# A change to a kernel

A Trainium2 kernel in raw Bass. Each change is traced through the code before it is run; then its result is given, and at the end why.

## The inputs

From the reference program:

~~~python
kernel_name = 'mk_decoder_postln_d2_seqx_r4_977c6f'
~~~

The reference program's inputs, by name, type and shape:

~~~text
x: float32 [8, 256, 512]
ctx_1024: float32 [8, 256, 256]
fside_BxSx2_0: float32 [8, 256, 2]
mask_BxS2_bf1: bool [8, 256]
L0_attn_Wq: float32 [512, 2048]
L0_attn_Wk: float32 [512, 512]
L0_attn_Wv: float32 [512, 512]
L0_attn_Wo: float32 [2048, 512]
L0_xattn_Wq: float32 [512, 2048]
L0_xattn_Wk: float32 [256, 1024]
L0_xattn_Wv: float32 [256, 1024]
L0_xattn_Wo: float32 [2048, 512]
L0_ffn_gate_w: float32 [8, 512]
L0_ffn_W: float32 [512, 512]
L0_ffn_atoms: float32 [64, 4096]
L0_ffn_expert_atom_weights: float32 [8, 64]
L0_ffn_importance: float32 [8, 4096]
L0_ffn_mask_idx: int32 [4096]
L1_attn_Wq: float32 [512, 512]
L1_attn_Wk: float32 [512, 128]
L1_attn_Wv: float32 [512, 128]
L1_attn_Wo: float32 [512, 512]
L1_xattn_Wq: float32 [512, 512]
L1_xattn_Wkv: float32 [256, 1024]
L1_xattn_Wout: float32 [512, 512]
L1_xattn_bout: float32 [512]
L1_ffn_SU_ug: float32 [512]
L1_ffn_SU_dp: float32 [2048]
L1_ffn_Wscale_ug: float32 [4096]
L1_ffn_Wscale_dp: float32 [512]
L1_ffn_W_up: float32 [2048, 512]
L1_ffn_W_gate: float32 [2048, 512]
L1_ffn_W_down: float32 [512, 2048]
~~~

## The kernel

This version passes the check below. Parts that the changes do not touch are left out, as marked.

~~~python
import numpy as np
import concourse.bass as bass
from concourse import mybir
from contextlib import ExitStack
FP32 = mybir.dt.float32
INT32 = mybir.dt.int32
FP32R = mybir.dt.float32r
BF16 = mybir.dt.bfloat16
ALU = mybir.AluOpType
ACT = mybir.ActivationFunctionType
AX = mybir.AxisListType
P = 128
BATCH, SEQ, DIM = 8, 256, 512
TILES = SEQ // P
NTILE = BATCH * TILES
DC = DIM // P
# ... lines 17 to 19 left out
HW = 16
SETS = NSPARSE // P
LOW = -1e30
FLOOR = -3e38
EPS = 1e-5
C_ID, C_OWN, C_BAND, C_CAUSAL, C_HAD, C_NHAD, C_COS, C_SIN, C_FREQ, C_RANK, C_BEFORE, C_SPARE, C_OWN_T, C_SLOT = (
    0, 128, 256, 512, 768, 896, 1024, 1056, 1088, 1096, 1112, 1240, 1241, 1369)
C_COLS = C_SLOT + 2 * NTILE + EXPERTS
def constants():
# ... lines 29 to 31 left out
    own = np.where(i[None, :] <= i[:, None], 0.0, LOW)
    prev = np.where(i[None, :] > i[:, None], 0.0, LOW)
    c[:, C_OWN:C_OWN + P] = own
    c[:, C_BAND:C_BAND + P] = prev
    c[:, C_BAND + P:C_BAND + 2 * P] = own
    c[:, C_CAUSAL + P:C_CAUSAL + 2 * P] = own
# ... lines 38 to 53 left out
    c[:, C_OWN_T:C_OWN_T + P] = own.T
# ... lines 55 to 57 left out
class Chip:
    def __init__(self, nc, ctx):
        sb = lambda name, shape, dt=FP32: ctx.enter_context(nc.sbuf_tensor(name, shape, dt))
        self.nc = nc
        self.x = sb("x_all", [P, NTILE + TILES, DIM])
        self.const = sb("const", [P, C_COLS])
        self.ident = self.const[:, C_ID:C_ID + P]
# ... lines 65 to 72 left out
        sb = lambda name, shape: ctx.enter_context(self.nc.sbuf_tensor(f"{name}_{tag}", shape, FP32))
# ... lines 74 to 113 left out
STAGE_UNITS = 8
# ... lines 115 to 118 left out
class WideWeights:
    KINDS = ("wk", "wv", "wq", "wo")
    def __init__(self, nc, ctx, self_drams, cross_drams):
        sb = lambda name, shape, dt=FP32: ctx.enter_context(nc.sbuf_tensor(f"{name}_w", shape, dt))
        self.drams = (self_drams, cross_drams)
        self.hi, self.lo = {}, {}
        for kind, shape in (("wk", [P, 512]), ("wv", [P, 512]), ("wq", [P, HEADS_OF_UNIT, DC, P]), ("wo", [P, HEADS_OF_UNIT, DIM])):
# ... lines 126 to 132 left out
        wo = lambda u: [("wo", u, h) for h in range(4)]
        wq = lambda u: [("wq", u, h) for h in range(4)]
        self.first = [("wk", 0, 0), ("wv", 0, 0)] + wq(0)
        self.pieces = list(self.first)
        for u in range(UNITS):
            n = u + 1
            if n < STAGE_UNITS:
                self.pieces += [("wk", n, 0)] + wo(u) + [("wv", n, 0)] + wq(n)
            elif n < UNITS:
                self.pieces += wo(u) + [("wk", n, 0)] + wq(n)[0:3] + [("wv", n, 0)] + wq(n)[3:]
            else:
                self.pieces += wo(u)
# ... lines 145 to 149 left out
    def load(self, sp, n):
# ... lines 151 to 153 left out
        wq, wk, wv, wo = self.drams[u // STAGE_UNITS]
        of_stage = u % 4
        to = self.staging[:, n % STAGED, :]
        if kind in ("wk", "wv"):
            dram = wk if kind == "wk" else wv
# ... lines 159 to 162 left out
        elif kind == "wq":
            at = (4 * of_stage + h) * P
            src = wq.rearrange("(c p) n -> p c n", p=P)[:, :, at:at + P]
            to = to.rearrange("p (c n) -> p c n", c=DC)
        else:
            at = (4 * of_stage + h) * P
            src = wo[at:at + P, :]
        sp.dma_start(to, src).then_inc(self.staged[n % STAGED], 16)
    def divide(self, pool, n):
# ... lines 172 to 175 left out
        if kind == "wq":
            hi, lo = (a[:, h, :, :].rearrange("p c n -> p (c n)") for a in (hi, lo))
        elif kind == "wo":
# ... lines 179 to 184 left out
def attention_wide(nc, chip, w, table, ctx_hi, ctx_dram, mask_dram):
    HALF_ITEMS = ITEMS_WIDE // 2
    cross = lambda i: i >= HALF_ITEMS
# ... lines 188 to 196 left out
    for i in range(ITEMS_WIDE):
        base = 8 * (i - 1)
        if i % 8 < 2:
            if cross(i):
                for k, at in enumerate((0, 1)):
                    put(base + at, ("c", i, k))
            for k, at in enumerate((4, 5, 6, 7) if cross(i) else (0, 1, 4, 5)):
                put(base + at, ("x", i, k))
# ... lines 205 to 217 left out
    sb = lambda name, shape, dt=FP32: c.enter_context(nc.sbuf_tensor(f"{name}_w", shape, dt))
# ... lines 219 to 234 left out
    with c:
        s = {n: c.enter_context(nc.semaphore(f"{n}_w")) for n in (
            "mask_loaded", "ctx_loaded", "maskcol_ready", "ctx_masked", "bias_ready",
            "side_ready", "side_hi", "side_lo", "q_ready", "q_hi", "q_lo",
            "scores_ready", "masked", "exp_ready", "probs_ready", "probsT_ready", "probsT_hi", "probsT_lo",
# ... lines 240 to 264 left out
        def _(sp):
# ... lines 266 to 268 left out
            def load_context(b):
                if b >= 2:
                    sp.wait_ge(s["side_ready"], nth["c", item_of_pair(b // 2 - 1), b % 2])
                sp.dma_start(ctx_sb[:, b % 2, :, :], ctx_dram[b, :, :].rearrange("(t p) d -> p t d", p=P))\
                  .then_inc(s["ctx_loaded"], 16)
            for n in range(first_pieces, len(w.pieces)):
                kind, u, h = w.pieces[n]
                w.load(sp, n)
                if kind == "wq" and 1 <= u <= 5:
                    table.clear_rows(sp, 4 * (u - 1) + h)
                if (kind, h) == ("wq", 0) and u in CONTEXT_AT:
# ... lines 280 to 282 left out
                    for q in range(2):
                        load_context(2 * CONTEXT_AT.index(u) + q)
            sp.wait_ge(s["norm_ready"], 8)
        @block.gpsimd
        def _(pool):
            for n in range(first_pieces, len(w.pieces)):
                kind, u, h = w.pieces[n]
                if u >= 1:
                    i = 2 * u - 1
                    if kind == "wk":
                        pool.wait_ge(s["side_ready"], nth["k", i, 1])
                    elif kind == "wv":
                        pool.wait_ge(s["side_ready"], nth["v", i, 1])
                    elif kind == "wq":
# ... lines 297 to 300 left out
                if kind == "wq" and 1 <= u <= 4:
                    at = 2 * (4 * (u - 1) + h)
                    table.add_sets(pool, range(at, at + 2))
                if (kind, h) == ("wq", 1) and u in CONTEXT_AT:
# ... lines 305 to 313 left out
        def _(pe):
            def products(to, pairs):
                for n, (a, b) in enumerate(pairs):
                    last = pe.matmul(to, a, b, start=(n == 0), stop=(n == len(pairs) - 1), skip_group_check=True)
# ... lines 318 to 322 left out
            def side_use(t, what):
# ... lines 324 to 341 left out
                elif kind == "k":
                    pe.wait_ge(w.split["wk"], unit_of(i) + 1)
                    if cross(i):
                        weight = [lambda cc, a=a: a[:, cc * 2 * P + k * P:cc * 2 * P + (k + 1) * P] for a in (w.hi["wk"], w.lo["wk"])]
                        moving = [lambda cc, a=a: a[:, par, cc, :] for a in (ctx_hi, ctx_lo)]
                        last = products(b[:, :], thrice(weight, moving, CC))
                    else:
                        weight = [lambda cc, a=a: a[:, cc * P:(cc + 1) * P] for a in (w.hi["wk"], w.lo["wk"])]
                        moving = [lambda cc, a=a: a[:, par, cc, k * SEQ:(k + 1) * SEQ] for a in (x_hi, x_lo)]
                        last = products(b[:, 0:SEQ], thrice(weight, moving, DC))
                else:
                    pe.wait_ge(w.split["wv"], unit_of(i) + 1)
                    source, chunks = ((ctx_hi, ctx_lo), CC) if cross(i) else ((x_hi, x_lo), DC)
                    width, at = (2 * P, k * P) if cross(i) else (P, 0)
                    moving = [lambda cc, a=a: a[:, cc * width + at:cc * width + at + P] for a in (w.hi["wv"], w.lo["wv"])]
# ... lines 357 to 360 left out
            def query(t):
                j, part = divmod(t, 2)
                i, h = j // 4, j % 4
                if part == 0:
# ... lines 365 to 368 left out
                    pe.wait_ge(w.split["wq"], 4 * unit_of(i) + h + 1)
                weight = [lambda cc, a=a: a[:, h, cc, :] for a in (w.hi["wq"], w.lo["wq"])]
                moving = [lambda cc, a=a: a[:, i % 2, cc, :] for a in (x_hi, x_lo)]
                all_ = thrice(weight, moving, DC)
                for n in range(6 * part, 6 * part + 6):
                    last = pe.matmul(pair_bank(j)[:, :], *all_[n], start=(n == 0), stop=(n == 11), skip_group_check=True)
                if part:
                    last.then_inc(s["q_ready"], 1)
            def scores(n):
                i, h, q = step_of(n)
                pe.wait_ge(s["q_lo"], n // 2 + 1)
                if n >= 2:
                    pe.wait_ge(s["masked"], n - 1)
# ... lines 382 to 404 left out
            def values(n):
# ... lines 406 to 413 left out
                for k in range(TILES):
# ... lines 415 to 418 left out
                    for a, b in ((vh, ph), (vh, pl), (vl, ph)):
                        last = pe.matmul(obank[:, col + q0:col + SEQ], a, b, start=(m == 0), stop=(m == 5), skip_group_check=True)
                        m += 1
                last.then_inc(s["heads_ready"], 1)
            def output(m):
# ... lines 424 to 430 left out
                pe.wait_ge(w.split["wo"], 4 * unit_of(i) + 2 * part + 2)
                for h in (2 * part, 2 * part + 1):
                    slot = oT_slot(i, h, q)
                    hi, lo = o_hi[:, slot, t * P:(t + 1) * P], o_lo[:, slot, t * P:(t + 1) * P]
                    for a, b in ((hi, w.hi["wo"]), (hi, w.lo["wo"]), (lo, w.hi["wo"])):
                        first = h == 0 and a is hi and b is w.hi["wo"]
                        last = pe.matmul(out[t][:, :], a, b[:, h, :], start=first, stop=(h == 3 and a is lo), skip_group_check=True)
# ... lines 438 to 452 left out
        def _(act):
# ... lines 454 to 457 left out
            for t in range(FIRST, END):
# ... lines 459 to 462 left out
                if live(t - 3):
                    n = t - 3
                    i, h, q = step_of(n)
                    act.wait_ge(s["masked"], n + 1)
# ... lines 467 to 470 left out
                    last.then_inc(s["exp_ready"], 1)
# ... lines 472 to 483 left out
        def _(dve):
            def remainder(dst, src, hi):
                return dve.tensor_tensor(dst, src, hi.bitcast(FP32), ALU.subtract)
            def normalise(n):
                i, h, q = step_of(n)
                r = n % ROUNDS_OF_PROBS
                dve.wait_ge(s["exp_ready"], n + 1)
# ... lines 491 to 496 left out
            def mask(n):
# ... lines 498 to 504 left out
                for tile in range(TILES):
                    keys = SEQ if cross(i) or tile else P
                    if cross(i):
                        hide = bias[:, i % 2, q, :]
                    else:
                        hide = chip.const[:, C_BAND:C_BAND + 2 * P] if tile else chip.const[:, C_OWN:C_OWN + P]
                    last = dve.tensor_tensor_reduce(
                        out=probs[:, r, tile, 0:keys], in0=score[n % 2][:, tile * SEQ:tile * SEQ + keys], in1=hide,
                        scale=-CROSS_SCALE if cross(i) else -SELF_SCALE, scalar=TOP, op0=ALU.add, op1=ALU.min,
                        accum_out=low[:, r, tile:tile + 1])
                last.then_inc(s["masked"], 1)
# ... lines 516 to 575 left out
        sb = lambda name, width, dt: ctx.enter_context(nc.sbuf_tensor(name, [P, width], dt))
# ... lines 577 to 604 left out
def start(nc, chip, x_dram, const_dram, t, atoms_dram, mix_dram, importance_dram, index_dram, weights):
    c = ExitStack()
    big = c.enter_context(nc.sbuf_tensor("expert_big", [P, 12288], FP32))
    carve = Carve(c.enter_context(nc.sbuf_tensor("expert_work", [P, 4096], FP32)), 4096)
# ... lines 609 to 617 left out
    before = carve(SETS)
# ... lines 619 to 622 left out
    with c:
# ... lines 624 to 630 left out
        def _(sp):
            sp.dma_start(index, index_dram.rearrange("(p i) -> p i", i=SETS)).then_inc(s["index_loaded"], 16)
            sp.dma_start(mix, mix_dram).then_inc(s["mix_loaded"], 16)
            sp.dma_start(chip.const[:, :], const_dram).then_inc(s["const_loaded"], 16)
# ... lines 635 to 647 left out
        def _(pe):
            ident8 = chip.const[0:EXPERTS, C_ID:C_ID + EXPERTS]
# ... lines 650 to 664 left out
            for n in range(SETS // 4):
                if n >= 2:
                    pe.wait_ge(s["same_ready"], 4 * (n - 1))
                for i in range(4 * n, 4 * n + 4):
                    last = pe.matmul(chip.bank[3 + n % 2][:, P * (i % 4):P * (i % 4 + 1)],
                                     indexf[:, i:i + 1].to_broadcast([P, P]), chip.ident, start=True, stop=True)
# ... lines 671 to 685 left out
        def _(dve):
# ... lines 687 to 721 left out
            dve.tensor_tensor(earlier, same, chip.const[:, C_BEFORE:C_BEFORE + P].unsqueeze(1)
                              .to_broadcast([P, SETS, P]), ALU.mult)
# ... lines 724 to 728 left out
            dve.tensor_scalar(colf, dest, -1.0, chip.const[:, C_SPARE:C_SPARE + 1], ALU.mult, ALU.add)
# ... lines 730 to 737 left out
class RotaryTables:
# ... lines 739 to 746 left out
        sb = lambda name, shape: ctx.enter_context(self.nc.sbuf_tensor(name, shape, FP32))
# ... lines 748 to 759 left out
    def angles(self, dve, chip):
# ... lines 761 to 766 left out
        freq = chip.const[:, C_FREQ:C_FREQ + 4]
        for axis in range(2):
            dve.tensor_tensor(ang[:, :, 4 * axis:4 * axis + 4],
                              pos[:, :, axis:axis + 1].to_broadcast([P, self.NT, 4]),
                              freq.unsqueeze(1).to_broadcast([P, self.NT, 4]), ALU.mult)
# ... lines 772 to 791 left out
def experts(nc, chip, t, gate_dram, w_dram, rotary):
# ... lines 793 to 804 left out
    carve = Carve(c.enter_context(nc.sbuf_tensor("work_m", [P, 11264], FP32)), 11264)
# ... lines 806 to 817 left out
    before = carve(NTILE + 1, EXPERTS)
    m1, m2, k1, k2, d, g1, g2 = (carve(NTILE) for _ in range(7))
# ... lines 820 to 827 left out
    rank = chip.const[:, C_RANK:C_RANK + EXPERTS].unsqueeze(1).to_broadcast([P, NTILE, EXPERTS])
# ... lines 829 to 831 left out
    wide = lambda a: a.unsqueeze(2).to_broadcast([P, NTILE, EXPERTS])
    by_tile = lambda cols: cols.rearrange("p (t e) -> p t e", t=NTILE)
    ranks, counts = (by_tile(chip.bank[1][:, i * NTILE * EXPERTS:(i + 1) * NTILE * EXPERTS]) for i in range(2))
    with c:
        s = {n: c.enter_context(nc.semaphore(f"{n}_m")) for n in (
            "w_loaded", "gate_loaded", "chunk_used", "chunk_used2", "wT_ready", "wT_copied", "xs_ready",
            "xT_ready", "xT_copied", "logits_ready", "logits_read", "margin_ready", "exp_ready", "sent_ready",
            "ranks_ready", "dest_ready", "slots_known", "dense_ready", "dense_copied", "slot_turned",
            "slot_copied", "slot_done", "product_copied", "stats_ready", "x_ready")}
# ... lines 841 to 846 left out
        def _(sp):
# ... lines 848 to 864 left out
            sp.wait_ge(s["x_ready"], 2)
        @block.tensor
        def _(pe):
            def transpose_pair(pair):
                for u in range(2):
                    pe.wait_ge(s["xs_ready"], 2 * pair + u + 1)
# ... lines 871 to 885 left out
            for cc in range(DC):
                last = pe.transpose(logits_bank[:, EXPERTS * cc:EXPERTS * (cc + 1)], gate_rows[:, cc * P:(cc + 1) * P],
                                    chip.const[0:EXPERTS, C_ID:C_ID + EXPERTS])
# ... lines 889 to 902 left out
            pe.matmul(ranks, chip.const[:, C_BEFORE:C_BEFORE + P], sent, start=True, stop=True)
            pe.matmul(counts, chip.const[:, C_HAD:C_HAD + 1].to_broadcast([P, P]), sent, start=True, stop=True)\
# ... lines 905 to 951 left out
        def _(act):
            copy = lambda dst, src: act.activation(dst, src, ACT.Copy)
            def transposed(pair):
                for u in range(2):
                    for j in range(2):
                        act.wait_ge(s["xT_ready"], 4 * pair + 2 * u + j + 1)
# ... lines 958 to 974 left out
            def stage_pair(pair):
                for u in range(2):
                    copy(xs[u][:, :, :], chip.x[:, bass.ds((2 * pair + u) * TILES, TILES), :]).then_inc(s["xs_ready"], 1)
# ... lines 978 to 981 left out
            act.activation(d, d, ACT.Exp).then_inc(s["exp_ready"], 1)
            act.wait_ge(s["chunk_used2"], DC)
            act.drain().then_inc(s["dense_copied"], 2)
            def dense_share(pair):
                act.drain()
                for i in range(2 * TILES):
                    act.wait_ge(s["dense_ready"], 2 * TILES * pair + i + 1)
                    act.activation(ticks[:, i:i + 1], chip.const[:, 0:1], ACT.Copy)
                    copy(total[:, bass.ds(2 * TILES * pair + i, 1), :], out[i % TILES][:, :]).then_inc(s["dense_copied"], 1)
# ... lines 991 to 1006 left out
            last.then_inc(s["x_ready"], 1)
        @block.vector
        def _(dve):
            def stage_pair(pair):
                for u in range(2):
                    dve.tensor_copy(xs[u][:, :, :], chip.x[:, bass.ds((2 * pair + u) * TILES, TILES), :]).then_inc(s["xs_ready"], 1)
            def read_logits(pair):
                dve.tensor_scalar(logit[:, bass.ds(pair * 2 * TILES, 2 * TILES), :],
# ... lines 1015 to 1038 left out
            pick(logit, m1, k1, one)
# ... lines 1040 to 1067 left out
            dve.tensor_tensor(place, place, slots.unsqueeze(1).to_broadcast([P, NTILE, EXPERTS]), ALU.add)
# ... lines 1069 to 1075 left out
            dve.tensor_tensor(ended, chip.const[:, C_SLOT:C_SLOT + SLOTS_OF_TOKENS].unsqueeze(2)
                              .to_broadcast([P, SLOTS_OF_TOKENS, EXPERTS]),
                              end.unsqueeze(1).to_broadcast([P, SLOTS_OF_TOKENS, EXPERTS]), ALU.is_ge)
# ... lines 1079 to 1085 left out
            dve.wait_ge(s["exp_ready"], 1)
# ... lines 1087 to 1139 left out
            last.then_inc(s["x_ready"], 1)
# ... lines 1141 to 1165 left out
NH, VW = 32, 32
class PrepOrder:
    BANKS = 3
    def __init__(self, uses):
        self.bank, self.ready, self.engine, self.nth, self.free = {}, {}, {}, {}, {}
        done, last = {"act": 0, "dve": 0}, []
        for i, (name, item) in enumerate(uses):
            e = "dve" if name in ("k0", "k1", "q0", "q1", "h0", "h1", "h2", "h3", "out0", "out1") else "act"
            done[e] += 1
            self.bank[name, item], self.ready[name, item] = i % self.BANKS, i + 1
# ... lines 1176 to 1178 left out
def attention_narrow(nc, chip, rotary, self_weights, cross_weights, ctx_dram, bias_dram):
    ITEMS = 2 * BATCH
    PAIRS = NH // 2
    SCALE = 0.25
    ROWS = 3 * HW
    SLOT_PAIRS = 3
    VP = HW + 2
    cross = lambda n: n >= BATCH
# ... lines 1187 to 1191 left out
    GROUPS = ((0, 6), (6, 10), (10, PAIRS))
    GROUP_NAMES = ("negA", "negB", "negC")
    group_of = lambda pair: [i for i, (lo, hi) in enumerate(GROUPS) if lo <= pair < hi][0]
    def step(n, at):
# ... lines 1196 to 1206 left out
        else:
            put(a, g, [at - 8])
        if at == 0:
            put(a, f, ["h0", "h2"])
            put(a, g, ["kT11"])
            put(b, g, wide(g, "kT12", "kT13"))
            put(b, g, ["q0"])
        elif at == 1:
            put(a, f, ["h1", "h3"])
        elif at == 2:
            put(a, now, ["negB"])
            put(b, f, wide(f, "hT0", "hT1"))
        elif at == 3:
            put(a, g, ["q1"])
        elif at == 4:
            put(b, f, ["out0"])
        elif at == 5:
            put(a, g, ["qT00"])
            put(b, g, ["qT01"])
        elif at == 6:
            put(b, f, ["out1"])
        elif at == 7:
            put(a, g, ["qT10"])
            put(b, g, ["qT11", "qT02"])
        elif at == 8:
            put(a, now, ["negC"])
            put(b, g, ["qT03", "qT12"])
        elif at == 9:
            put(a, g, ["v0"])
            put(b, g, ["qT13"])
        elif at == 10:
            put(a, g, ["v1"])
            put(b, e, ["xT0"])
        elif at == 11:
            put(a, e, ["xT1"])
            put(b, e, wide(e, "ctxT"))
        elif at == 12:
            put(a, e, ["k0"])
        elif at == 13:
            put(a, e, ["k1"])
        elif at == 14:
            put(a, g, ["negA"])
            put(b, e, ["kT00"])
        elif at == 15:
            put(a, e, ["kT01"])
            put(a, e, wide(e, "kT02"))
            put(b, e, wide(e, "kT03"))
            put(b, e, ["kT10"])
        return a, b
    before = [(x, 0) for x in ("xT0", "xT1", "k0", "k1", "kT00", "kT01", "kT10")]
    after = [(x, ITEMS - 1) for x in ("h0", "h2", "h1", "h3", "hT0", "hT1", "out0", "out1")]
    whole = before + [u for n in range(-1, ITEMS) for at in range(PAIRS) for slot in step(n, at) for u in slot] + after
    uses = PrepOrder([u for u in whole if isinstance(u[0], str)])
    c = ExitStack()
    sb = lambda name, shape, dt=FP32: c.enter_context(nc.sbuf_tensor(f"{name}_n", shape, dt))
    wq, wo = sb("wq", [P, DC, DIM]), sb("wo", [P, DC, DIM])
    wk_all, wv_all = sb("wk", [P, CC * DIM]), sb("wv", [P, CC * DIM])
    wk = lambda n: wk_all[:, 0:kv_chunks(n) * kv_heads(n) * HW].rearrange("p (c n) -> p c n", c=kv_chunks(n))
    wv = lambda n: wv_all[:, 0:kv_chunks(n) * kv_heads(n) * HW].rearrange("p (c n) -> p c n", c=kv_chunks(n))
    qT, kT = sb("qT", [P, 2, PAIRS, SEQ], FP32R), sb("kT", [P, 2, PAIRS, SEQ], FP32R)
    v = sb("v", [P, 2, TILES, NH * VP + VW - VP])
    parts = sb("parts", [P, TILES, NH, 4 * HW])
    rot, turn = sb("rot", [P, DIM]), sb("turn", [P, DIM])
    mx, neg_hl = sb("mx", [P, 3, 3 * 12]), sb("neg_hl", [P, 3, TILES, NH])
    negT = sb("negT", [P, 3, SEQ], FP32R)
    probsT = sb("probsT", [P, SLOT_PAIRS, 2, 2 * SEQ])
    heads, heads_n, headsT = sb("heads", [P, NH // 4, SEQ]), sb("heads_n", [P, TILES, DIM]), sb("headsT", [P, DC, SEQ])
    residual = lambda n: heads_n if cross(n) else headsT[:, :, :].rearrange("p a b -> p (a b)").rearrange("p (t d) -> p t d", t=TILES)
# ... lines 1275 to 1281 stand in the diff
    kv_src = lambda n: ctxT if cross(n) else xT
    x_tile = lambda n, t: chip.x[:, batch_of(n) * TILES + t, :]
    half = lambda h, rows: slice(64 * (h % 2), 64 * (h % 2) + rows)
    masked = lambda bank: bank.rearrange("p (a b) -> p a b", b=SEQ)[:, :, 0:P]
    with c:
        s = {n: c.enter_context(nc.semaphore(f"{n}_n")) for n in (
# ... lines 1288 to 1294 stand in the diff
            q_dram, k_dram, v_dram, o_dram = self_weights
            sp.dma_start(wk(0), k_dram.rearrange("(c p) n -> p c n", p=P)).then_inc(s["wk_loaded"], 16)
            sp.dma_start(wq[:, :, :], q_dram.rearrange("(c p) n -> p c n", p=P)).then_inc(s["wq_loaded"], 16)
            sp.dma_start(wv(0), v_dram.rearrange("(c p) n -> p c n", p=P)).then_inc(s["wv_loaded"], 16)
            sp.dma_start(wo[:, :, :], o_dram.rearrange("(c p) n -> p c n", p=P)).then_inc(s["wo_loaded"], 16)
            for n in range(ITEMS):
                for i, (name, (lo, hi)) in enumerate(zip(GROUP_NAMES, GROUPS)):
                    sp.wait_ge(s["prep_act"], uses.nth[name, n])
                    for r in range(2):
                        for l in range(2):
                            row, at = 64 * r + ROWS + l, 16 * l + (hi - lo) * r
                            sp.dma_start(qT[row:row + 1, n % 2, lo:hi, :].bitcast(FP32),
                                         negT[at:at + hi - lo, i, :].bitcast(FP32))\
                              .then_inc(s[f"{name}_there"], 16)
            sp.wait_ge(s["x_ready"], ITEMS)
        @block.gpsimd
        def _(pool):
            q_dram, k_dram, v_dram, o_dram = cross_weights
# ... lines 1313 to 1324 stand in the diff
                    .then_inc(s["ctx_loaded"], 16)
                if b == 1:
                    pool.wait_ge(s["prep_ready"], uses.ready["out1", BATCH - 1])
                    pool.dma_start(wo[:, :, :], o_dram.rearrange("(c p) n -> p c n", p=P)).then_inc(s["wo_cross_loaded"], 16)
            pool.wait_ge(s["ctx_loaded"], 16 * BATCH)
        @block.tensor
        def _(pe):
            def claim(name, n):
                free = uses.free[name, n]
                if free:
                    pe.wait_ge(s[f"prep_{free[0]}"], free[1])
                return prep[uses.bank[name, n]]
            def read(name, n):
                pe.wait_ge(s[f"prep_{uses.engine[name, n]}"], uses.nth[name, n])
            def four(b, block):
                for i in range(4):
                    last = pe.transpose(b[:, P * i:P * (i + 1)], block(i), chip.ident)
                return last
            def project(b, src, t, w, width, chunks):
                for cc in range(chunks):
                    last = pe.matmul(b[:, 0:width], src[:, cc, t * P:(t + 1) * P], w[:, cc, :],
                                     start=(cc == 0), stop=(cc == chunks - 1))
                return last
            def prepare(name, n):
                b = claim(name, n)
                if name in ("xT0", "xT1"):
                    if cross(n):
                        pe.wait_ge(s["x_ready"], batch_of(n) + 1)
                    j = int(name[2])
                    last = four(b, lambda i: x_tile(n, i % 2)[:, (2 * j + i // 2) * P:(2 * j + i // 2 + 1) * P])
                elif name == "ctxT":
                    pe.wait_ge(s["ctx_loaded"], 16 * (batch_of(n) + 1))
                    last = four(b, lambda i: ctx_sb[:, i % 2, i // 2 * P:(i // 2 + 1) * P])
                elif name in ("k0", "k1"):
                    if name == "k0":
                        read("ctxT" if cross(n) else "xT1", n)
                        pe.wait_ge(s["wk_cross_loaded" if cross(n) else "wk_loaded"], 16)
                    last = project(b, kv_src(n), int(name[1]), wk(n), kv_heads(n) * HW, kv_chunks(n))
                elif name in ("v0", "v1"):
                    if name == "v0":
                        pe.wait_ge(s["wv_cross_loaded" if cross(n) else "wv_loaded"], 16)
                    last = project(b, kv_src(n), int(name[1]), wv(n), kv_heads(n) * HW, kv_chunks(n))
                elif name in ("q0", "q1"):
                    if name == "q0":
                        read("xT1", n)
                        pe.wait_ge(s["wq_cross_loaded" if cross(n) else "wq_loaded"], 16)
                    last = project(b, xT, int(name[1]), wq, DIM, DC)
                elif name[0:2] in ("kT", "qT"):
                    t, n4 = int(name[2]), int(name[3])
                    pe.wait_ge(s["split"], 4 * n + (0 if name[0] == "k" else 2) + t + 1)
                    blocks = parts[:, t, :, :].rearrange("p (b two) w -> p b (two w)", two=2)
                    last = four(b, lambda i: blocks[:, 4 * n4 + i, :])
                else:
                    i = GROUP_NAMES.index(name)
                    pe.wait_ge(s["neg_ready"], 3 * n + i + 1)
                    for t in range(TILES):
                        last = pe.transpose(b[0:NH, t * P:(t + 1) * P], neg_hl[:, i, t, :], chip.ident)
                last.then_inc(s["prep_ready"], 1)
            def first_scores(n, pair):
                if pair % 4 == 0:
                    read(f"qT0{pair // 4}", n)
                    read(f"qT1{pair // 4}", n)
                pe.wait_ge(s["scores_read"], n * PAIRS + pair)
                for t in range(TILES):
                    for h in (2 * pair, 2 * pair + 1):
                        q = qT[half(h, ROWS), n % 2, pair, t * P:(t + 1) * P]
                        if cross(n):
                            out, keys = score[:, h % 2, t * SEQ:(t + 1) * SEQ], SEQ
                        else:
                            out, keys = score[:, h % 2, t * P:t * P + (t + 1) * P], (t + 1) * P
                        last = pe.matmul(out, q, kT[half(h, ROWS), n % 2, key_block(n, h), 0:keys],
                                         start=(t == 0), stop=cross(n), skip_group_check=True)
                        if cross(n) and t == TILES - 1:
                            last.then_inc(s["scores_ready"], 1)
                if not cross(n):
                    for h in range(2):
                        pe.matmul(masked(score[:, h, :]), ident16[:, :], own16[:, :].unsqueeze(1).to_broadcast([P, 2, P]),
                                  start=False, stop=True, skip_group_check=True).then_inc(s["scores_ready"], 1)
            def second_scores(n, pair):
                if pair in (lo for lo, _ in GROUPS):
                    pe.wait_ge(s[f"{GROUP_NAMES[group_of(pair)]}_there"], 64 * (n + 1))
                pe.wait_ge(s["exp_ready"], n * PAIRS + pair)
                for k in range(TILES):
                    for h in (2 * pair, 2 * pair + 1):
                        keys = kT[half(h, ROWS + 2), n % 2, key_block(n, h), k * P:(k + 1) * P]
# ... lines 1410 to 1427 stand in the diff
                for k in range(TILES):
                    q0 = 0 if cross(n) else k * P
                    for i in range(4):
                        h = 4 * quad + i
                        kv = h if cross(n) else h // 4
                        last = pe.matmul(hbank[VW * i:VW * (i + 1), col + q0:col + SEQ],
                                         v[:, n % 2, k, VP * kv:VP * kv + VW],
                                         probsT[:, (n * PAIRS + h // 2) % SLOT_PAIRS, h % 2, k * SEQ:(k + 1) * SEQ - q0],
                                         start=(k == 0), stop=(k == TILES - 1), skip_group_check=True)
                        if k == TILES - 1:
                            last.then_inc(s["values_ready"], 1)
            def finish(name, n):
                b = claim(name, n)
                i = int(name[-1])
                if name[:-1] == "h":
                    pe.wait_ge(s["heads_copied"], 8 * n + 4 * (i % 2) + 4)
                    t = i // 2
                    last = four(b, lambda j: heads[:, 4 * (i % 2) + j, t * P:(t + 1) * P])
                elif name[:-1] == "hT":
                    read(f"h{2 + i}", n)
                    last = four(b, lambda j: heads_n[:, j % 2, (2 * i + j // 2) * P:(2 * i + j // 2 + 1) * P])
                else:
                    if i == 0:
                        read("hT1" if cross(n) else "h3", n)
                        pe.wait_ge(s["wo_cross_loaded" if cross(n) else "wo_loaded"], 16)
                    for j in range(DC):
                        if cross(n):
                            a = headsT[:, j, i * P:(i + 1) * P]
                        else:
                            a = heads_n[:, j % 2, 2 * i * P + j // 2:2 * (i + 1) * P:2]
                        last = pe.matmul(b[:, :], a, wo[:, j, :], start=(j == 0), stop=(j == DC - 1))
                last.then_inc(s["prep_ready"], 1)
            def emit(name, n):
                if isinstance(name, int):
                    first_scores(n, name)
                elif name[0] == "h" or name[0:3] == "out":
                    finish(name, n)
                else:
                    prepare(name, n)
            pe.wait_ge(s["consts_ready"], 1)
            for name, n in before:
                emit(name, n)
            for n in range(-1, ITEMS):
                for at in range(PAIRS):
                    if n >= 0:
                        second_scores(n, at)
                    early, late = step(n, at)
                    for name, item in early:
                        emit(name, item)
                    if at == 0 and n >= 1:
                        values(n - 1, 7)
                    elif n >= 0 and at >= 2 and at % 2 == 0:
                        values(n, at // 2 - 1)
                    for name, item in late:
                        emit(name, item)
            values(ITEMS - 1, 7)
            for name, n in after:
                emit(name, n)
        @block.scalar
        def _(act):
            copy = lambda dst, src: act.activation(dst, src, ACT.Copy)
            flat = lambda a: a.rearrange("p a b -> p (a b)")
            def evacuate(name, n):
                act.wait_ge(s["prep_ready"], uses.ready[name, n])
                b = prep[uses.bank[name, n]]
                if name in ("xT0", "xT1"):
                    j = int(name[2])
                    last = copy(flat(xT[:, 2 * j:2 * j + 2, :]), b[:, :])
                elif name == "ctxT":
                    last = copy(flat(ctxT[:, :, :]), b[:, :])
                elif name in ("v0", "v1"):
# ... lines 1499 to 1513 left out
            def mine(ops):
                return [(x, n) for x, n in ops if isinstance(x, str) and uses.engine[x, n] == "act"]
            def exponentials(n, pair):
                act.wait_ge(s["scoresT_ready"], 2 * (n * PAIRS + pair + 1))
                turn_ = n * PAIRS + pair
                if turn_ >= SLOT_PAIRS:
                    act.wait_ge(s["values_ready"], 4 * ((turn_ - SLOT_PAIRS) // 2 + 1))
                cols = 2 * SEQ if cross(n) else SEQ + P
                act.activation(probsT[:, turn_ % SLOT_PAIRS, :, 0:cols], scoreT[:, :, 0:cols], ACT.Exp, scale=SCALE)\
                   .then_inc(s["exp_ready"], 1)
            def keep_heads(n, quad):
                turn_ = n * 8 + quad
                act.wait_ge(s["values_ready"], 4 * (turn_ + 1))
                if n >= 1:
                    act.wait_ge(s["prep_ready"], uses.ready["h2" if quad < 4 else "h3", n - 1])
                col = turn_ % 2 * SEQ
                copy(heads[:, quad, :], hbank[:, col:col + SEQ]).then_inc(s["heads_copied"], 1)
# ... lines 1531 to 1533 left out
            for n in range(-1, ITEMS):
                for at in range(PAIRS):
# ... lines 1536 to 1550 left out
        def _(dve):
            def take(name, n):
                dve.wait_ge(s["prep_ready"], uses.ready[name, n])
                return prep[uses.bank[name, n]]
            def rotate(name, n):
# ... lines 1556 to 1563 left out
                else:
                    cos = chip.const[:, C_COS + HW * t:C_COS + HW * (t + 1)]
                    sin = chip.const[:, C_SIN + HW * t:C_SIN + HW * (t + 1)]
                wide = lambda a, w: a.unsqueeze(1).to_broadcast([P, heads_, w])
# ... lines 1568 to 1578 left out
                if q:
                    dve.wait_ge(s["prep_ready"], max(uses.ready[f"kT{t}{i}", n] for i in turns(n)))
                twice = r.unsqueeze(2).to_broadcast([P, heads_, 2, HW])
# ... lines 1582 to 1596 left out
            def maxima(n, pair):
                dve.wait_ge(s["scores_ready"], 2 * (n * PAIRS + pair + 1))
                i = group_of(pair)
                lo, hi = GROUPS[i]
                at, other = 12 * i + pair - lo, hi - lo
# ... lines 1602 to 1605 left out
                dve.tensor_reduce(to.rearrange("p t h -> p h t"), seen, AX.X, ALU.max).then_inc(s["scores_read"], 1)
                if pair == hi - 1:
                    negate(n, i, 2 * other)
            def negate(n, i, heads_):
                dve.drain()
                mine_ = slice(12 * i, 12 * i + heads_)
                if not cross(n):
                    dve.tensor_tensor(mx[:, 1, mine_], mx[:, 1, mine_], mx[:, 2, mine_], ALU.max)
                    dve.drain()
                top = mx[:, 0:TILES, mine_]
                hi, lo = neg_hl[:, i, :, 0:heads_], neg_hl[:, i, :, 16:16 + heads_]
                dve.tensor_scalar(hi.bitcast(FP32R), top, -1.0, None, ALU.mult)
                dve.drain()
                dve.scalar_tensor_tensor(lo, top, -1.0, hi, ALU.mult, ALU.subtract)
                dve.drain().then_inc(s["neg_ready"], 1)
            def normalise(name, n):
                i = int(name[1])
                b = take(name, n)[:, :].rearrange("p (h w) -> p h w", w=VW)
                dve.reciprocal(rden[:, :], b[:, :, HW])
                dve.drain()
                t = i // 2
                dst = heads_n[:, t, 256 * (i % 2):256 * (i % 2) + 256].rearrange("p (h w) -> p h w", w=HW)
                dve.tensor_tensor(dst, b[:, :, 0:HW], rden[:, :].unsqueeze(2).to_broadcast([P, NH // 2, HW]),
                                  ALU.mult).then_inc(s["prep_dve"], 1)
                dve.drain()
            def add_residual(name, n):
                t = int(name[3])
                b = take(name, n)
                dve.tensor_tensor(residual(n)[:, t, :], b[:, :], x_tile(n, t), ALU.add).then_inc(s["prep_dve"], 1)
            def norm_stage(part, n):
                if part == 0:
                    dve.drain()
                    if cross(n):
                        dve.wait_ge(s["bias_loaded"], 16)
                        dve.tensor_tensor(residual(n)[:, :, :], residual(n)[:, :, :],
                                          bout[:, :].unsqueeze(1).to_broadcast([P, TILES, DIM]), ALU.add)
                        dve.drain()
                elif part == 1:
                    for t in range(TILES):
                        dve.bn_stats(stat[:, t, 0:6], residual(n)[:, t, :])
                    dve.drain()
                    for t in range(TILES):
                        dve.bn_aggr(stat[:, t, 6:8], stat[:, t, 0:6])
                    dve.drain()
                elif part == 2:
                    rsqrt(dve, rstd[:, :], stat[:, :, 7], var[:, :], newton[:, :])
                else:
                    for t in range(TILES):
                        last = dve.tensor_scalar(x_tile(n, t), residual(n)[:, t, :], stat[:, t, 6:7], rstd[:, t:t + 1],
                                                 ALU.subtract, ALU.mult)
                    last.then_inc(s["x_ready"], 1)
                    dve.drain()
            def do(name, n):
                if isinstance(name, int):
                    maxima(n, name)
                elif uses.engine[name, n] == "dve":
                    if name[0] == "h":
                        normalise(name, n)
                    elif name[0:3] == "out":
                        add_residual(name, n)
                    else:
                        rotate(name, n)
            for i in range(2):
                dve.memset(v[:, i, :, :], 0.0)
                dve.drain()
                dve.memset(v[:, i, :, 0:NH * VP].rearrange("p t (h w) -> p t h w", w=VP)[:, :, :, HW:HW + 1], 1.0)
            for t in range(TILES):
                dve.memset(parts[:, t, :, ROWS:ROWS + 2], 1.0)
                dve.memset(parts[:, t, :, ROWS + 2:], 0.0)
# ... lines 1675 to 1681 stand in the diff
            for n in range(-1, ITEMS):
                for at in range(PAIRS):
                    early, late = step(n, at)
                    for name, item in early:
                        do(name, item)
                    if n >= 1 and at in (7, 8, 9, 10):
                        norm_stage(at - 7, n - 1)
                    for name, item in late:
                        do(name, item)
            for name, n in after:
                do(name, n)
            for part in range(4):
                norm_stage(part, ITEMS - 1)
INTER = 2048
MC = INTER // P
BLOCK = 2
NBLOCK = MC // BLOCK
GROUP = 512
NGROUP = NTILE * P // GROUP
GT = GROUP // P
def hadamard_inputs(nc, chip, y_hi, y_lo, down, sign_up_dram, down_dram, scale_down_dram):
    with ExitStack() as c:
        sb = lambda name, shape: c.enter_context(nc.sbuf_tensor(name, shape, FP32))
        rows = sb("down_rows", [P, DC, INTER])
        sign, scale = sb("sign_up", [P, DC]), sb("scale_down", [P, DC])
        half, folded = sb("half_turned", [P, DC, SEQ]), sb("folded", [P, DC, SEQ])
        chip.sequence_buffers(c, "h")
        xs, xT = chip.xs, chip.xT
        s = {n: c.enter_context(nc.semaphore(f"{n}_h")) for n in (
            "small_loaded", "scaled", "ready", "copied", "folded", "xs_ready", "hi_ready", "lo_ready",
            "xT_ready", "xT_copied", "down_ready", "down_copied", "h_ready", "h_copied", "pair_read", "y_ready")}
        rows_loaded = [c.enter_context(nc.semaphore(f"rows_loaded{o}_h")) for o in range(DC)]
        turn, had, xbank, ybank = chip.bank[0:2], chip.bank[2:4], chip.bank[4:6], chip.bank[6:8]
        h128 = chip.const[:, C_HAD:C_HAD + P]
        block = c.enter_context(nc.Block())
        @block.sync
        def _(sp):
            with nc.allow_non_contiguous_dma(reason="512 signs and scales onto the partitions"):
                sp.dma_start(sign[:, :], sign_up_dram.rearrange("(c p) -> p c", p=P)).then_inc(s["small_loaded"], 16)
                sp.dma_start(scale[:, :], scale_down_dram.rearrange("(c p) -> p c", p=P)).then_inc(s["small_loaded"], 16)
            for o in range(DC):
                sp.dma_start(rows[:, o, :], down_dram[o * P:(o + 1) * P, :]).then_inc(rows_loaded[o], 16)
        @block.tensor
        def _(pe):
            for b in range(BATCH + 1):
                chunks = (2 * b, 2 * b + 1) if b < BATCH else ()
                if b < BATCH:
                    pe.wait_ge(s["xs_ready"], b + 1)
                    for j in range(2):
                        if b >= 1:
                            pe.wait_ge(s["xT_copied"], 2 * b - 1 + j)
                        for i in range(4):
                            cc, t = 2 * j + i // 2, i % 2
                            last = pe.transpose(xbank[j][:, P * i:P * i + P], xs[:, t, cc * P:(cc + 1) * P], chip.ident)
                        last.then_inc(s["xT_ready"], 1)
                if b == 0:
                    pe.wait_ge(s["scaled"], DC)
                for m in chunks:
                    if m >= 2:
                        pe.wait_ge(s["down_copied"], m - 1)
                    for o in range(DC):
                        last = pe.transpose(turn[m % 2][:, P * o:P * (o + 1)], rows[:, o, m * P:(m + 1) * P], chip.ident)
                    last.then_inc(s["down_ready"], 1)
                if b >= 1:
                    pe.wait_ge(s["folded"], b)
                    for j in range(2):
                        if b >= 2:
                            pe.wait_ge(s["lo_ready"], 2 * b - 3 + j)
                        for i in range(2):
# ... lines 1751 to 1833 left out
def hadamard_ffn(nc, chip, sign_up_dram, sign_down_dram, scale_up_dram, scale_down_dram,
                 up_dram, gate_dram, down_dram):
    with ExitStack() as c:
        sb = lambda name, shape, dt=FP32: c.enter_context(nc.sbuf_tensor(name, shape, dt))
# ... lines 1838 to 1950 left out
        def _(dve):
# ... lines 1952 to 1967 left out
            def pair_of_blocks(i, upper):
                for par in range(2):
# ... lines 1970 to 1973 left out
                    for m in range(BLOCK):
                        rows_m = h[:, :].unsqueeze(1)
# ... lines 1976 to 2006 left out
        sb = lambda name, shape: c.enter_context(nc.sbuf_tensor(name, shape, FP32))
# ... lines 2008 to 2033 left out
def decoder(nc, x, ctx_1024, fside, mask, const, a0_wq, a0_wk, a0_wv, a0_wo, x0_wq, x0_wk, x0_wv, x0_wo,
            gate_w, ffn_w, atoms, mix, importance, mask_idx, a1_wq, a1_wk, a1_wv, a1_wo,
            x1_wq, x1_wkv, x1_wout, x1_bout, su_ug, su_dp, ws_ug, ws_dp, w_up, w_gate, w_down, out):
    with ExitStack() as ctx:
        chip = Chip(nc, ctx)
        with ExitStack() as c:
# ... lines 2040 to 2042 left out
            start(nc, chip, x, const, table, atoms, mix, importance, mask_idx, weights)
# ... lines 2044 to 2051 left out
_INS = ['x', 'ctx_1024', 'fside_BxSx2_0', 'mask_BxS2_bf1', 'const', 'L0_attn_Wq', 'L0_attn_Wk', 'L0_attn_Wv', 'L0_attn_Wo',
# ... lines 2053 to 2056 left out
def kernel(**inputs):
# ... lines 2058 to 2061 left out
    for name in _INS:
        a = constants() if name == 'const' else np.ascontiguousarray(inputs[name])
# ... lines 2064 to 2069 left out
~~~

## The check

Each version is built for the chip and then run in the instruction-level simulator with its race detector on. The run must end, and the outputs must be finite and agree with the reference within bounds. A version can fail by a data race, a semaphore race, a deadlock, NaN or inf, wrong values, a read of memory that it has not written, or a refusal by the build. The simulator fills memory that was never written with NaN and refuses most reads of bytes that still belong to an earlier tile.

## Change 1, to the kernel above

~~~diff
--- before.py
+++ after.py
@@ -1275,7 +1275,7 @@
     xT, ctx_sb, ctxT = sb("xT", [P, DC, SEQ]), sb("ctx", [P, TILES, CTX_DIM]), sb("ctxT", [P, CC, SEQ])
     bout = sb("bout", [P, DIM])
     rden = sb("rden", [P, NH // 2])
-    ident16, own16, hide16 = sb("ident16", [P, P], BF16), sb("own16", [P, P], BF16), sb("hide16", [P, P], BF16)
+    ident16, own16 = sb("ident16", [P, P], BF16), sb("own16", [P, P], BF16)
     stat, var, rstd, newton = sb("stat", [P, TILES, 8]), sb("var", [P, TILES]), sb("rstd", [P, TILES]), sb("newton", [P, TILES])
     score, scoreT = chip.banks[0], chip.banks[1]
     prep, hbank = [chip.bank[4], chip.bank[5], chip.bank[6]], chip.bank[7]
@@ -1288,7 +1288,7 @@
             "wq_loaded", "wk_loaded", "wv_loaded", "wo_loaded",
             "wq_cross_loaded", "wk_cross_loaded", "wv_cross_loaded", "wo_cross_loaded", "bias_loaded", "ctx_loaded", "consts_ready",
             "prep_ready", "prep_act", "prep_dve", "split", "scores_ready", "scores_read", "neg_ready",
-            "negA_there", "negB_there", "negC_there", "scoresT_ready", "exp_ready", "values_ready", "heads_copied", "x_ready")}
+            "negA_there", "negB_there", "negC_there", "scoresT_ready", "exp_ready", "hidden", "values_ready", "heads_copied", "x_ready")}
         block = c.enter_context(nc.Block())
         @block.sync
         def _(sp):
@@ -1313,12 +1313,25 @@
             pool.dma_start(bout[:, :], bias_dram.partition_broadcast(P)).then_inc(s["bias_loaded"], 16)
             pool.dma_start(ctx_sb[:, :, :], ctx_dram[0, :, :].rearrange("(t p) d -> p t d", p=P))\
                 .then_inc(s["ctx_loaded"], 16)
-            pool.wait_ge(s["prep_ready"], uses.ready["k1", BATCH - 1])
-            pool.dma_start(wk(BATCH), k_dram.rearrange("(c p) n -> p c n", p=P)).then_inc(s["wk_cross_loaded"], 16)
-            pool.wait_ge(s["prep_ready"], uses.ready["q1", BATCH - 1])
-            pool.dma_start(wq[:, :, :], q_dram.rearrange("(c p) n -> p c n", p=P)).then_inc(s["wq_cross_loaded"], 16)
-            pool.wait_ge(s["prep_ready"], uses.ready["v1", BATCH - 1])
-            pool.dma_start(wv(BATCH), v_dram.rearrange("(c p) n -> p c n", p=P)).then_inc(s["wv_cross_loaded"], 16)
+            def hide(n, pair):
+                turn_ = n * PAIRS + pair
+                pool.wait_ge(s["exp_ready"], turn_ + 1)
+                own = probsT[:, turn_ % SLOT_PAIRS, :, :].rearrange("p h (a b) -> p h a b", b=SEQ)[:, :, :, 0:P]
+                pool.affine_select(own, own, [[0, 2], [0, TILES], [1, P]], ALU.is_ge, nothing, base=0, channel_multiplier=-1)\
+                    .then_inc(s["hidden"], 1)
+            nothing = pool.to_reg(0.0)
+            for n in range(BATCH):
+                for pair in range(PAIRS):
+                    hide(n, pair)
+                    if (n, pair) == (BATCH - 3, PAIRS - 1):
+                        pool.wait_ge(s["prep_ready"], uses.ready["k1", BATCH - 1])
+                        pool.dma_start(wk(BATCH), k_dram.rearrange("(c p) n -> p c n", p=P)).then_inc(s["wk_cross_loaded"], 16)
+                    if (n, pair) == (BATCH - 2, 7):
+                        pool.wait_ge(s["prep_ready"], uses.ready["q1", BATCH - 1])
+                        pool.dma_start(wq[:, :, :], q_dram.rearrange("(c p) n -> p c n", p=P)).then_inc(s["wq_cross_loaded"], 16)
+                    if (n, pair) == (BATCH - 2, PAIRS - 1):
+                        pool.wait_ge(s["prep_ready"], uses.ready["v1", BATCH - 1])
+                        pool.dma_start(wv(BATCH), v_dram.rearrange("(c p) n -> p c n", p=P)).then_inc(s["wv_cross_loaded"], 16)
             for b in range(1, BATCH):
                 pool.wait_ge(s["prep_ready"], uses.ready["ctxT", BATCH + b - 1])
                 pool.dma_start(ctx_sb[:, :, :], ctx_dram[b, :, :].rearrange("(t p) d -> p t d", p=P))\
@@ -1410,18 +1423,17 @@
                         q0 = 0 if cross(n) else k * P
                         last = pe.matmul(scoreT[:, h % 2, k * SEQ:(k + 1) * SEQ - q0], keys,
                                          qT[half(h, ROWS + 2), n % 2, pair, q0:SEQ],
-                                         start=(k == 0), stop=cross(n), skip_group_check=True)
-                        if cross(n) and k == TILES - 1:
+                                         start=(k == 0), stop=True, skip_group_check=True)
+                        if k == TILES - 1:
                             last.then_inc(s["scoresT_ready"], 1)
-                if not cross(n):
-                    for h in range(2):
-                        pe.matmul(masked(scoreT[:, h, :]), ident16[:, :], hide16[:, :].unsqueeze(1).to_broadcast([P, 2, P]),
-                                  start=False, stop=True, skip_group_check=True).then_inc(s["scoresT_ready"], 1)
             def values(n, quad):
                 turn_ = n * 8 + quad
                 if quad == 0:
                     read("v1", n)
-                pe.wait_ge(s["exp_ready"], n * PAIRS + 2 * quad + 2)
+                if cross(n):
+                    pe.wait_ge(s["exp_ready"], n * PAIRS + 2 * quad + 2)
+                else:
+                    pe.wait_ge(s["hidden"], n * PAIRS + 2 * quad + 2)
                 if turn_ >= 2:
                     pe.wait_ge(s["heads_copied"], turn_ - 1)
                 col = turn_ % 2 * SEQ
@@ -1675,7 +1687,6 @@
             dve.memset(neg_hl[:, :, :, :], 0.0)
             dve.tensor_copy(ident16[:, :], chip.ident)
             dve.tensor_copy(own16[:, :], chip.const[:, C_OWN:C_OWN + P])
-            dve.tensor_copy(hide16[:, :], chip.const[:, C_OWN_T:C_OWN_T + P])
             dve.drain().then_inc(s["consts_ready"], 1)
             for name, n in before:
                 do(name, n)
~~~

### Trace

1. Hunks in the diff's order.
   - 1275: removes the SBUF tensor `hide16` (128 BF16 per partition).
   - 1288: adds semaphore `hidden`.
   - 1313: GpSimd gains `hide(n, pair)`, run 8 × 16 = 128 times on `probsT`. The three cross weight DMAs (`wk`, `wq`, `wv`) move inside that loop. The `for b in range(1, BATCH)` context loads stay after it.
   - 1410: self items lose the `hide16` matmuls into `scoreT`. `scoresT_ready` is now incremented by the k = 1 score matmul, with `stop=True`.
   - 1410, same hunk: `values` waits on `hidden` instead of `exp_ready` for self items.
   - 1675: drops the `hide16` copy.

2. Geometry of the mask. In `exponentials`, self items write `cols = SEQ + P` = 384 columns per head. In `values`, k = 0 reads columns 0:256 and k = 1 reads 256:384, which are queries 128..255. The view `(a b)` with b = 256, cut to `0:P`, gives columns 0:128 and 256:384, the two diagonal blocks. Partition is the key and the last index is the query. The pattern `[1, P]` with `channel_multiplier=-1` and `is_ge` keeps query − key ≥ 0, so the kept triangle is right in both blocks, and every byte selected was written by the exponential.

3. Is the operand allowed for GpSimd? `probsT` is FP32 in SBUF, and GpSimd is barred from PSUM. `nothing = pool.to_reg(0.0)` is executed before the first call of `hide`. The Trainium skill does not say how `affine_select` takes its fill, so nothing is concluded against it.

4. Do unmasked scores break the exponential? The negative maximum in rows `ROWS:ROWS+2` covers visible keys only, so a hidden key can give an exponential above 1. Overflow needs 0.25 × difference above about 88, a difference above 350 for 16-wide heads. The input scale is not printed. The select replaces those values with zero rather than multiplying them. No failure follows from the printed lines.

5. `scoresT_ready` count. Before: two per pair. Now the k = 1 matmul of each head increments, again two per pair. `exponentials` waits for 2·(turn + 1). The Trainium skill's tensor engine page says matmuls complete in program order, so the k = 0 writes have landed as well. Within a head, k = 0 has `start` and clears that bank's bits; k = 1 writes disjoint columns and overwrites. The head alternation touches the two halves `scoreT[:, h % 2]`, as cross items do. The accumulated values stay sound.

6. Slot reuse in `probsT` (3 slots). Turn 0: exponential, `exp_ready` = 1, hide, `hidden` = 1. Turn 1: `hidden` = 2, and `values(0, 0)` waits for 2. Turn 3 reuses slot 0, and ACT waits for `values_ready` ≥ 4·(0 // 2 + 1) = 4, which follows `hidden` ≥ 2. Turn 50: ACT waits for 4·(47 // 2 + 1) = 96, i.e. quads through turn 47, after their hides. Turn 128 (first cross) reuses the slot of turn 125 and waits for 4·63 = 252, covering turns 124 and 125. No access is left unordered here. GpSimd works in place, so each core touches its own partitions.

7. Now the GpSimd stream against the PE stream. Which item is `e` in `step(n, at)`? Its definition is left out, but `before` emits `xT0, xT1, k0, k1, kT00, kT01, kT10` for item 0, and the loop from n = -1 then emits `kT11` and `q0` for `g` at at = 0. So g = n + 1. The `e` uses at at = 10..15 (`xT0` … `kT10`) are, without the `wide` ones, exactly the list in `before`, so they must belong to the item after `g`: e = n + 2.

8. Weight DMAs. `k1` of item 7 is emitted at n = 5, at = 13; GpSimd waits for it after hide(5, 15). The PE needs `wk_cross_loaded` for `k0` of item 8 at n = 6, at = 12, which is later. `q1` of item 7 is at n = 6, at = 3; the wait stands after hide(6, 7); the need is `q0` of item 8 at n = 7, at = 0. `v1` of item 7 is at n = 6, at = 10; the wait stands after hide(6, 15); the need is n = 7, at = 9. None of these three closes a cycle.

9. Context DMAs. `ctx_dram[0]` is issued before the loop, giving `ctx_loaded` = 16, enough for item 8, whose `ctxT` is at n = 6, at = 11. Item 9 is `e` at n = 7. There `put(b, e, wide(e, "ctxT"))` at at = 11 emits `ctxT` of item 9, and the PE executes `pe.wait_ge(s["ctx_loaded"], 16 * (batch_of(n) + 1))`. Pairing b with `uses.ready["ctxT", BATCH + b - 1]` shows that item 9 takes b = 1, so the wait is for 32.

10. Who supplies the second 16? Only the b = 1 DMA, which now stands after the whole `for n in range(BATCH)` loop. To leave the loop GpSimd must pass hide(7, 15): `pool.wait_ge(s["exp_ready"], 128)`. The 128th increment comes from the exponential of (7, 15), which waits for `scoresT_ready` ≥ 256. Those are produced by `second_scores(7, 15)`, issued by the PE at n = 7, at = 15, four positions after the blocked at = 11.

11. Is there slack? The PE has issued `second_scores` through (7, 11), so `exp_ready` reaches at most 7·16 + 12 = 124. GpSimd finishes hide(7, 11) and blocks in hide(7, 12), which wants 125. ACT's exponential of (7, 12), which would give it, wants scores of (7, 12). The PE is held at `ctx_loaded` ≥ 32 with 16 present. The wait sits in the PE's in-order program, so nothing behind it runs. In the code before, this DMA followed only the `k1`, `q1` and `v1` item 7 waits and `ctxT` item 8, all reached by n = 6, at = 11. The cycle is PE → context DMA → GpSimd → ACT → PE.

12. Remaining places. The removed `hide16` has no other printed use. `masked` and `ident16` are still used by `first_scores`. `consts_ready` still follows a drain. The `hidden` total is 128, and the last self wait is 7·16 + 14 + 2 = 128, an exact match.

13. Weighing: mask geometry, counts and slot ordering hold. The context load placed behind all of item 7's hides closes a wait cycle on every schedule, and no data error precedes it in the printed lines. The forecast is a deadlock in the narrow attention, at n = 7, at = 11.

Verdict before the run: it deadlocks (chance of passing: 4 in 100).

### Result

The version deadlocked.

~~~text
DeadlockException: Deadlock detected!
simulate(): machine quiescent with 30 timeline(s) still parked — deadlock:
  core 0 I-22875: parked on SemWait { wait: SyncWait { sync_type: semaphore, id: 219, ant_name: Some("prep_act_n"), wait_mode: sem_ge_imm, wait_value: Some(177), wait_reg: None }, receive_overhead_ns: 0 }
  core 0 I-23254: parked on SemWait { wait: SyncWait { sync_type: semaphore, id: 229, ant_name: Some("exp_ready_n"), wait_mode: sem_ge_imm, wait_value: Some(125), wait_reg: None }, receive_overhead_ns: 35 }
  core 0 I-26959: parked on SemWait { wait: SyncWait { sync_type: semaphore, id: 216, ant_name: Some("ctx_loaded_n"), wait_mode: sem_ge_imm, wait_value: Some(32), wait_reg: None }, receive_overhead_ns: 29 }
[cut]
~~~

## Trying a fix

Steps 9 to 11 found it: `ctx_loaded_n` 32 is the PE's wait for `ctxT` of item 9, and `exp_ready_n` 125 is GpSimd's in `hide(7, 12)`. The cut message's `prep_act_n` 177 fits a downstream SP wait. The b = 1 context load must precede item 7's hides.

~~~diff
--- before.py
+++ after.py
@@ -1333,7 +1333,11 @@
                         pool.wait_ge(s["prep_ready"], uses.ready["v1", BATCH - 1])
                         pool.dma_start(wv(BATCH), v_dram.rearrange("(c p) n -> p c n", p=P)).then_inc(s["wv_cross_loaded"], 16)
+                        pool.wait_ge(s["prep_ready"], uses.ready["ctxT", BATCH])
+                        pool.dma_start(ctx_sb[:, :, :], ctx_dram[1, :, :].rearrange("(t p) d -> p t d", p=P))\
+                            .then_inc(s["ctx_loaded"], 16)
             for b in range(1, BATCH):
-                pool.wait_ge(s["prep_ready"], uses.ready["ctxT", BATCH + b - 1])
-                pool.dma_start(ctx_sb[:, :, :], ctx_dram[b, :, :].rearrange("(t p) d -> p t d", p=P))\
+                if b > 1:
+                    pool.wait_ge(s["prep_ready"], uses.ready["ctxT", BATCH + b - 1])
+                    pool.dma_start(ctx_sb[:, :, :], ctx_dram[b, :, :].rearrange("(t p) d -> p t d", p=P))\
                     .then_inc(s["ctx_loaded"], 16)
                 if b == 1:
~~~

After `hide(6, 15)`, the PE has already passed `ctxT` of item 8 at n = 6, at = 11, so the moved wait closes no cycle and the load precedes n = 7, at = 11. Each context still loads once, for 16 * BATCH in all. The `wo` load can stay: item 8 likely needs it only at n = 9. The remaining risk is a hidden second fault, chiefly overflow or a wrong mask from `affine_select`, which the deadlock kept from comparison. Chance of passing: 87 in 100.

The patched version passed the check.

The pass confirms that no other fault under this check lay behind the deadlock; the patched version was not run on a chip. The patch cures the cycle and keeps `hide` and the removal of `hide16`. The second context load now waits for `hide(6, 15)`. That the load must precede item 7's hides was too strict: it need only stand before `hide(7, 12)`, since the scores of (7, 11) are issued ahead of the PE's wait for it. That item 8 needs `wo` only at n = 9 rests on the left-out head of `step`.

## Why change 1 failed

The rule comes from the code: each engine's waits run in program order, so a load behind a loop depends on everything that the loop waits for. Before the change no wait on `exp_ready` stood ahead of the b = 1 load on GpSimd's queue, so the PE's wait could be met while later scores were still unissued. A chip would hang as well (not run), since these are real semaphore waits.

The trace in hindsight. The verdict before the run was right. Steps 9 to 11 decided it and hold: the need, the single supplier behind the hide loop, and the point at which `exp_ready` stops. Step 7 inferred e = n + 2 and g = n + 1 because the head of `step` is left out, and step 9 inferred the batch of item 9. The parked values fit e = n + 2 and that batch. The patched version keeps `hide` and still leaves out `hide16`, and its pass settles, for this check and its inputs, the doubts left open in step 3 about the fill and in step 4 about overflow. It also supports the weight placement of step 8.

To carry over. When an engine that issues loads is also given a loop of per-step compute with waits, find for each load still queued behind that loop the first consumer, and check that each of the loop's waits can be met without work that stands behind that consumer.
